# A change to a kernel

A Trainium2 kernel in raw Bass. Each change is traced through the code before it is run; then its result is given, and at the end why.

## The inputs

The reference program's inputs, by name, type and shape:

~~~text
r_user_idx: int32 [2048]
r_context_idx: int32 [2048, 3]
L0_rec_edge_index: int32 [2, 200000]
L0_rec_user_emb: float32 [12500, 64]
L0_rec_service_emb: float32 [12500, 64]
L0_rec_W1: float32 [64, 128]
L0_rec_att_src1: float32 [2, 64]
L0_rec_att_dst1: float32 [2, 64]
L0_rec_b1: float32 [128]
L0_rec_W2: float32 [128, 64]
L0_rec_att_src2: float32 [1, 64]
L0_rec_att_dst2: float32 [1, 64]
L0_rec_b2: float32 [64]
L0_rec_fc_w: float32 [256, 12500]
L0_rec_fc_b: float32 [12500]
~~~

## The kernel

This version passes the check below. Parts that the changes do not touch are left out, as marked.

~~~python
from contextlib import ExitStack, contextmanager
import numpy as np
import concourse.bass as bass
from concourse import mybir
F32 = mybir.dt.float32
F32R = mybir.dt.float32r
I32 = mybir.dt.int32
BF16 = mybir.dt.bfloat16
ALU = mybir.AluOpType
ACT = mybir.ActivationFunctionType
AX = mybir.AxisListType
P = 128
NODES = 12500
EDGES = 200000
D = 64
HEADS1, HEADS2 = 2, 1
BATCH = 2048
CTX = 3
SLOPE = 0.2
EPS = 1e-16
NEG = -1e30
NODE_BITS = 14
FIELD = (1 << NODE_BITS) - 1
NODE_AT = NODE_BITS + 1
TAG = 1 << (NODE_AT + NODE_BITS)
DUMMY = NODES << NODE_AT | TAG | 1
COLS = 2048
# ... lines 28 to 30 left out
IN_PARTS = 125
# ... lines 32 to 37 left out
ROWS = 64
GROUPS = 2 * (-(-(EDGES + NODES) // (P * ROWS * 2)))
TILES = GROUPS * ROWS
CHUNK = 4
CHUNKS = -(-(NODES + P) // (CHUNK * P))
ASKED = BATCH * CTX
WIDTH = CHUNKS * CHUNK * P
CHUNKS2 = -(-(ASKED + P) // (CHUNK * P))
WIDTH2 = CHUNKS2 * CHUNK * P
GRANULE = 4
ROWS2 = 32
PER_TILE = P // GRANULE
# ... lines 50 to 55 stand in the diff
LOADS = D + 1
ROW1 = LOADS + 2 * HEADS1
ROW2 = LOADS + 2 * HEADS2
class Mem:
    def __init__(self, nc, stack, stage):
        self.nc, self.stack, self.stage = nc, stack, stage
    def sbuf(self, name, shape, dtype=F32):
        return self.stack.enter_context(self.nc.sbuf_tensor(f"{self.stage}_{name}", shape, dtype))
    def psum(self, name, shape, dtype=F32):
        return self.stack.enter_context(self.nc.psum_tensor(f"{self.stage}_{name}", shape, dtype))
    def sem(self, name):
        return self.stack.enter_context(self.nc.semaphore(f"{self.stage}_{name}"))
class Steps:
    def __init__(self, eng, sem, base=0):
        self.eng, self.sem, self.base, self.n = eng, sem, base, 0
    def did(self, ins):
        ins.then_inc(self.sem, 1)
        self.n += 1
        return self.n
    def settle(self, n=None):
        self.eng.wait_ge(self.sem, self.base + (self.n if n is None else n))
    def then(self, ins):
        self.did(ins)
        self.settle()
def as_float(bits):
    return float(np.array(bits, np.int32).view(np.float32))
def weights_and_sort(nc, dram, keep):
    with ExitStack() as stack:
# ... lines 84 to 93 left out
        per = NODES // IN_PARTS
        table = m.sbuf("table", [IN_PARTS, per, ROW1])
        nodes = m.sbuf("nodes", [IN_PARTS, per, D])
# ... lines 97 to 105 left out
        turned = m.psum("turned", [P, COLS])
# ... lines 107 to 110 left out
        turned_nodes = [ps_w1t, ps_w2t]
# ... lines 112 to 128 left out
        ident = keep["ident"]
# ... lines 130 to 135 left out
        step = m.sem("step")
# ... lines 137 to 157 left out
        block = stack.enter_context(nc.Block())
        banks = COLS // BANK
        back_order = [b for h in range(banks // 2) for b in (banks // 2 + h, h)]
        def bank(b, size=BANK):
# ... lines 162 to 284 left out
            nc.tensor.matmul(ps_count[:, 1, 0:1], keep["before"][:, :], asked_until[:, P - 1:P], start=True, stop=True
                             ).then_inc(counted, 1)
# ... lines 287 to 317 left out
        def _(dve):
# ... lines 319 to 334 left out
                look.then(v.tensor_scalar(keep["before"][:, :], keep["lane"][:, :], part_float[:, 0:1], None,
                                          ALU.is_gt))
# ... lines 337 to 381 left out
            def exchange_then_turn(to, of, dist):
                for b in back_order:
                    a = pairs(of[:, bank(b)], dist)
                    compare(pairs(to[:, bank(b)], dist), a[LOW], a[HIGH], LOW, HIGH).then_inc(before_turn, 1)
# ... lines 386 to 392 left out
            def exchange_turned_back(to, n):
                for h in range(banks // 2):
                    dve.wait_ge(upper_ready, (n - 1) * (banks + banks // 2) + banks + h + 1)
                    dve.wait_ge(after_turn, (2 * n - 1) * banks + back_order.index(h) + 1)
# ... lines 397 to 400 left out
            for k in range(1, COL_BITS):
# ... lines 402 to 410 left out
                for j in reversed(range(k)):
# ... lines 412 to 420 left out
                    at, other = other, at
            for k in range(COL_BITS, COL_BITS + PART_BITS + 1):
                n = k - COL_BITS
                if n == 0:
                    mine.then(v.tensor_scalar(key_a[:, :], at[:, :], turn[:, 0:1], None, ALU.mult))
                    at = key_a
                else:
# ... lines 428 to 430 left out
                    of = turned
                    for j in reversed(range(n)):
                        to = key_b if (j % 2 == 0) else key_a
# ... lines 434 to 439 left out
                        of = to
                    if n == 1:
                        dve.sem_inc(before_turn, banks)
                    at = turned
                for j in reversed(range(COL_BITS)):
                    to = key_a if (at is not key_a) else key_b
                    if at is turned:
                        exchange_turned_back(to, n)
                    else:
                        exchange(to, at, 1 << j)
# ... lines 450 to 540 stand in the diff
        more = m.sbuf("more", [P, SHIFTS * GRANULE], I32)
        code = m.sbuf("code", [P, SHIFTS * GRANULE], I32)
        codes = m.sbuf("codes", [P, SHIFTS * GRANULE])
# ... lines 544 to 546 left out
        row = m.sbuf("row", [P, P])
# ... lines 548 to 550 left out
        loop = m.sbuf("loop", [P, P])
        first = m.sbuf("first", [P, 1])
        marks = m.sbuf("marks", [P, 3, P], BF16)
        turned = m.psum("turned", [P, 2, P])
        turned_first = m.psum("turned_first", [1, P])
        more_in = m.sem("more_in")
        step = m.sem("step")
        indexed = m.sem("indexed")
        turned_all = m.sem("turned_all")
        copied = m.sem("copied")
        marks_in = m.sem("marks_in")
        block = stack.enter_context(nc.Block())
        groups_in = P // ROWS2
        own = slice(GRANULE, GRANULE + P)
# ... lines 565 to 570 left out
        def _(sp):
            flat = dram["granules"].tensor
            for b in each_batch(sp):
                if b:
                    sp.wait_ge(copied, b)
                    sp.dma_start(more[:, :], bass.AP(tensor=flat, offset=b * P * P - GRANULE,
                                                     ap=[[P, P], [1, SHIFTS * GRANULE]])).then_inc(more_in, 16)
                sp.wait_ge(indexed, b + 1)
                for h in range(groups_in):
                    sp.dma_start(keep["marks2"][:, :, b * groups_in + h, :], marks[h * ROWS2:(h + 1) * ROWS2, :, :]
                                 ).then_inc(marks_in, 16)
                sp.wait_ge(marks_in, 16 * groups_in * (b + 1))
        @block.vector
        def _(dve):
            v = nc.vector
            mine = Steps(dve, step)
            for b in each_batch(dve):
                if b:
                    dve.wait_ge(more_in, 16 * b)
                    dve.wait_ge(marks_in, 16 * groups_in * b)
# ... lines 591 to 616 left out
                dve.sem_inc(indexed, 1)
                dve.wait_ge(turned_all, b + 1)
                tiles = slice(b * P, (b + 1) * P)
                mine.did(v.tensor_copy(keep["rows"][:, tiles], turned[:, 0, :]))
                mine.did(v.tensor_copy(keep["places"][:, tiles], turned[:, 1, :]))
                mine.then(v.tensor_copy(keep["window"][0:1, tiles], turned_first[:, :]))
                dve.sem_inc(copied, 1)
        @block.tensor
        def _(pe):
            for b in each_batch(pe):
                pe.wait_ge(indexed, b + 1)
                if b:
                    pe.wait_ge(copied, b)
                nc.tensor.transpose(turned[:, 0, :], row[:, :], keep["ident"][:, :])
                nc.tensor.transpose(turned[:, 1, :], place[:, :], keep["ident"][:, :])
                nc.tensor.transpose(turned_first[:, :], first[:, :], keep["ident"][:, :]).then_inc(turned_all, 1)
def clamp_indices(v, mine, idx, place, below):
    mine.then(v.tensor_copy(place[:, :], idx[:, :]))
# ... lines 635 to 641 stand in the diff
        x = scratch[:, n * COLS:(n + 1) * COLS]
        return x if dtype is F32 else x.bitcast(dtype)
    keys, low, edge, node = (wide(n, I32) for n in range(4))
    edges, nodes, asks, loops, others, state = (wide(n) for n in range(4, 10))
    until, need, own_row, row = wide(10), wide(11), wide(0), wide(4, I32)
    code, packed = wide(5, I32), wide(6, I32)
    room = scratch[:, 7 * COLS:12 * COLS].bitcast(BF16)
# ... lines 649 to 656 left out
    parts = m.sbuf("parts", [P, 4], BF16)
# ... lines 658 to 667 left out
    ps_parts = ps_choose[:, 8:8 + 4 * SHIFTS].rearrange("p (s c) -> p s c", c=4)
    ps_line = ps_choose[0:1, 256:256 + P]
    keys_in = m.sem("keys_in")
# ... lines 671 to 676 stand in the diff
    granules_out = m.sem("granules_out")
    counted = m.sem("counted")
    totals_ready = m.sem("totals_ready")
    onehots_ready = m.sem("onehots_ready")
    parts_ready = m.sem("parts_ready")
    bounds_ready = m.sem("bounds_ready")
    spread = m.sem("spread")
# ... lines 684 to 691 stand in the diff
        nc.gpsimd.iota(wanted[:, :], [[1, SHIFTS]], base=-1, channel_multiplier=PER_TILE,
                       allow_small_or_imprecise_dtypes=True).then_inc(consts, 1)
    def fetch(pool):
        pool.wait_ge(chosen_ready, 1)
        pool.wait_ge(granules_out, 16)
        for n in range(SHIFTS):
            nc.gpsimd.indirect_dma_start(
                keep["keys2"][:, n * GRANULE:(n + 1) * GRANULE], None, dram["granules"],
                bass.IndirectOffsetOnAxis(ap=keep["chosen"][:, n:n + 1], axis=0)).then_inc(chosen_in, 16)
        pool.wait_ge(chosen_in, 16 * SHIFTS)
    def tensor(pe):
        pe.wait_ge(scanned, 1)
        nc.tensor.matmul(ps_offset, keep["before"][:, :], until[:, COLS - 1:COLS], start=True, stop=True)
        nc.tensor.transpose(ps_line, state[:, COLS - 1:COLS], keep["ident"][:, :]).then_inc(turned, 1)
        pe.wait_ge(limited, 1)
        nc.tensor.matmul(ps_limit, line[0:1, 3, 0:P], keep["ones"][0:1, 0:1], start=True, stop=True).then_inc(turned, 1)
        pe.wait_ge(counted, 1)
        nc.tensor.matmul(ps_totals[:, 0:1], keep["before"][:, :], granules_until[:, per - 1:per], start=True, stop=True)
        nc.tensor.matmul(ps_totals[:, 1:2], keep["ones"][:, :], granules_until[:, per - 1:per], start=True, stop=True
                         ).then_inc(totals_ready, 1)
        pe.wait_ge(onehots_ready, 1)
        for n in range(SHIFTS):
            t = nc.tensor.matmul(ps_parts[:, n, :], above[:, n, :], parts[:, :], start=True, stop=True)
        t.then_inc(parts_ready, 1)
        for n in range(SHIFTS):
            if n >= SLOTS:
                pe.wait_ge(ranked, n - SLOTS + 1)
# ... lines 719 to 724 stand in the diff
            if n >= 2:
                act.wait_ge(ranked, n - 1)
            nc.scalar.activation(spare[:, n % 2, :], ps_free[n % SLOTS][:, :], ACT.Sign, bias=bounds[:, 0, n:n + 1], scale=-1.0,
                                 accum_out=counts[:, n:n + 1]).then_inc(ranked, 1)
    def vector(dve):
        v = nc.vector
        mine = Steps(dve, step)
        dve.wait_ge(keys_in, 16)
        mine.did(v.tensor_scalar(low, keys, (1 << NODE_AT) - 1, None, ALU.bitwise_and))
        mine.did(v.tensor_scalar(edge, keys, 1, FIELD, ALU.logical_shift_right, ALU.bitwise_and))
        mine.did(v.tensor_scalar(node, keys, NODE_AT, FIELD, ALU.logical_shift_right, ALU.bitwise_and))
        mine.settle()
        mine.did(v.tensor_scalar(asks, low, 0.0, None, ALU.is_equal))
# ... lines 738 to 749 stand in the diff
        mine.did(v.tensor_scalar(line[:, 1, 0:P], ps_line, 1.0, None, ALU.is_equal))
        mine.did(v.tensor_scalar(few[:, 0:1], ps_offset, 2.0, None, ALU.mult))
        mine.settle()
# ... lines 753 to 758 stand in the diff
        mine.did(v.tensor_copy(few[:, 1:2], ps_limit))
        mine.then(v.tensor_copy(row, own_row))
        mine.then(v.tensor_scalar(need, state, few[:, 1:2], few[:, 0:1], ALU.is_ge, ALU.add))
        mine.did(v.scalar_tensor_tensor(out=code, in0=until, scalar=2.0, in1=need, op0=ALU.mult, op1=ALU.add))
# ... lines 763 to 769 left out
        dve.sem_inc(packed_ready, 1)
        dve.sem_inc(counted, 1)
# ... lines 772 to 791 left out
        for n, to in enumerate((above, below)):
# ... lines 793 to 797 left out
        dve.sem_inc(onehots_ready, 1)
        dve.wait_ge(parts_ready, 1)
        mine.then(v.scalar_tensor_tensor(out=bounds[:, 1, :], in0=ps_parts[:, :, 0], scalar=64.0, in1=wanted[:, :],
                                         op0=ALU.mult, op1=ALU.subtract))
        mine.then(v.tensor_tensor(bounds[:, 1, :], ps_parts[:, :, 1], bounds[:, 1, :], ALU.add))
        mine.then(v.tensor_scalar(bounds[:, 0, :], bounds[:, 1, :], -1.0, 0.5 - centre, ALU.mult, ALU.add))
        dve.sem_inc(bounds_ready, 1)
        mine.did(v.tensor_copy(valid[:, :], ps_parts[:, :, 3]))
        mine.did(v.tensor_scalar(ids[:, :], ps_parts[:, :, 2], float(per), per / 2 - (GRANULES - 1), ALU.mult, ALU.add))
        mine.did(v.tensor_scalar(all_ids[:, :], wanted[:, :], 0.0, float(GRANULES), ALU.is_lt, ALU.mult))
# ... lines 808 to 814 stand in the diff
        mine.then(v.tensor_scalar(ids[:, :], ids[:, :], float(GRANULES - 1), few[:, 7:8], ALU.add, ALU.mult))
        mine.then(v.scalar_tensor_tensor(out=keep["chosen"][:, :], in0=all_ids[:, :], scalar=few[:, 5:6],
                                         in1=ids[:, :], op0=ALU.mult, op1=ALU.add))
        mine.then(v.scalar_tensor_tensor(out=few[:, 6:7], in0=few[:, 3:4], scalar=few[:, 7:8], in1=few[:, 5:6],
                                         op0=ALU.mult, op1=ALU.add))
        size_of = ROWS2 * PER_TILE
        mine.then(v.scalar_tensor_tensor(out=few_bits[:, 3:4], in0=few[:, 5:6], scalar=float(TILES * PER_TILE - 1),
                                         in1=few[:, 6:7], op0=ALU.mult, op1=ALU.add))
        mine.then(v.tensor_scalar(few_bits[:, 3:4], few_bits[:, 3:4], float(size_of - 1), None, ALU.add))
# ... lines 824 to 831 stand in the diff
@contextmanager
def only_if(eng, group, count):
    with eng.If(count > group):
# ... lines 835 to 848 stand in the diff
        both = 2 * heads
        width = LOADS + both
        fetched = m.sbuf("fetched", [P, 2 * rows, width])
        rows_now = m.sbuf("rows_now", [P, 2 * rows], I32)
        places_now = m.sbuf("places_now", [P, rows])
        weights_now = m.sbuf("weights_now", [P, heads, rows])
        onehot = m.sbuf("onehot", [P, SLOTS, heads, P])
        own_loop = m.sbuf("own_loop", [rows, heads, P])
        first = m.sbuf("first", [rows, P])
        last = m.sbuf("last", [rows, P])
# ... lines 859 to 869 left out
        weight = m.sbuf("weight", [rows, heads, P])
        old = m.sbuf("old", [1, heads])
        factor = m.sbuf("factor", [1, heads])
# ... lines 873 to 875 left out
        ps_sum = [m.psum(f"ps_sum{s}", [P, 512]) for s in range(SLOTS)]
        lane_close = ps_weights[:, 256:256 + P]
        turned_weights = ps_weights[:, 0:heads * rows].rearrange("p (h r) -> p h r", h=heads)
# ... lines 879 to 883 left out
        rows_copied = m.sem("rows_copied")
# ... lines 885 to 889 left out
        exponents_ready = m.sem("exponents_ready")
        weights_ready = m.sem("weights_ready")
        weights_turned = m.sem("weights_turned")
        weights_copied = m.sem("weights_copied")
        step = m.sem("step")
        lane_copied = m.sem("lane_copied")
        pe_passed = m.sem("pe_passed")
        pool_passed = m.sem("pool_passed")
# ... lines 898 to 904 stand in the diff
            if meanwhile:
# ... lines 906 to 915 stand in the diff
                            fetched[:, r, :], None, table,
                            bass.IndirectOffsetOnAxis(ap=rows_now[:, r:r + 1], axis=0)).then_inc(landed[half], 16)
            each_group(pool, 2, groups_most, always, count, two_groups)
            if meanwhile:
                meanwhile["fetch"](pool)
        if meanwhile:
            @block.sync
            def _(sp):
                meanwhile["sync"](sp)
        @block.tensor
        def _(pe):
            ident = keep["ident"]
            pe.sem_inc(summed, 2 * rows)
            if meanwhile:
                meanwhile["tensor"](pe)
            def two_groups(i):
                for half in range(2):
                    group = 2 * i + half
                    wait_alone(pe, landed[half], (i + 1) * (16 * rows), pe_passed)
# ... lines 935 to 938 left out
                    wait_alone(pe, tails_ready, group + 1, pe_passed)
# ... lines 940 to 944 left out
                    wait_alone(pe, carry_ready, group + 1, pe_passed)
                    nc.tensor.transpose(turned_carry[:, 0:both], carry[:, 0:rows], ident[0:both, 0:both])
                    nc.tensor.transpose(turned_carry[:, both:3 * heads], carry_back[:, 1:rows + 1],
                                        ident[0:heads, 0:heads]).then_inc(carry_turned, 1)
                    wait_alone(pe, weights_ready, group + 1, pe_passed)
                    for h in range(heads):
                        nc.tensor.transpose(turned_weights[:, h, :], weight[:, h, :], ident[0:rows, 0:rows])
                    nc.tensor.matmul(ps_factor, keep["ones"][0:1, 0:LOADS], factor[:, :], start=True, stop=True
                                     ).then_inc(weights_turned, 1)
                    for r in range(rows):
                        pe.wait_ge(onehot_ready, group * rows + (r + 1))
                        pe.wait_ge(added, group * rows + (r + 1))
                        nc.tensor.matmul(ps_sum[r % SLOTS][0:LOADS, 0:heads * P],
                                         fetched[:, half * rows + r, 0:LOADS],
                                         onehot[:, r % SLOTS].rearrange("p h c -> p (h c)"),
                                         start=True, stop=True).then_inc(summed, 1)
            each_group(pe, 2, groups_most, always, count, two_groups)
        @block.scalar
# ... lines 963 to 976 stand in the diff
            if meanwhile:
                meanwhile["vector"](dve)
            v.tensor_copy(lane_close, keep["lane"][:, :]).then_inc(lane_copied, 1)
# ... lines 980 to 986 stand in the diff
                mine = Steps(dve, step, group * steps)
                starts, ends = (marks[:, x, bass.ds(group, 1), :].rearrange("r o e -> r (o e)") for x in range(2))
                mine.did(v.tensor_tensor_scan(first[:, :], starts, starts, 0.0, ALU.min, ALU.min))
                mine.did(v.tensor_tensor_scan(last[:, ::-1], ends, ends, 0.0, ALU.min, ALU.min))
                dve.wait_ge(scores_turned, group + 1)
# ... lines 992 to 1011 left out
                dve.sem_inc(tails_ready, 1)
                dve.wait_ge(tails_turned, group + 1)
# ... lines 1014 to 1021 left out
                dve.sem_inc(carry_ready, 1)
                dve.wait_ge(carry_turned, group + 1)
# ... lines 1024 to 1049 left out
                dve.sem_inc(exponents_ready, 1)
                dve.wait_ge(weights_copied, group + 1)
                def add_run(q):
                    dve.wait_ge(summed, group * rows + (2 * rows + q + 1))
                    dve.wait_ge(added, group * rows + (SLOTS + q))
# ... lines 1055 to 1104 left out
        rows = m.sbuf("rows", [P, slots, CHUNK, ROW2])
# ... lines 1106 to 1111 left out
        pool_passed = m.sem("pool_passed")
# ... lines 1113 to 1118 left out
        rows_ready = m.sem("rows_ready")
        rows_copied = m.sem("rows_copied")
        ones_set = m.sem("ones_set")
        stored = [m.sem(f"stored{s}") for s in range(slots)]
        block = stack.enter_context(nc.Block())
        @block.gpsimd
        def _(pool):
            def step(i, k, j):
                if not (isinstance(i, int) and i < turn):
                    wait_alone(pool, divided, i - (turn - 1), pool_passed)
                for h in range(HEADS1):
                    pool.dma_start(inverse[h * D:(h + 1) * D, j, :],
                                   dram["inverses"][h:h + 1, bass.ds(i * size, size)].to_broadcast([D, size])
                                   ).then_inc(inverses_in[j], 16)
            pool.wait_ge(spread_out, 16)
            each_turn(pool, step)
# ... lines 1135 to 1184 left out
        def _(act):
            def copy_rows(i, k, j):
                slot = slot_of[j]
                act.wait_ge(rows_ready, i + 1)
                wait_past(act, stored[slot], 16 * chunks_in_slot_before(k, j))
                nc.scalar.copy(rows[:, slot, :, 0:D], ps_rows[slot][:, :, 0:D])
                nc.scalar.copy(rows[:, slot, :, LOADS:ROW2], ps_rows[slot][:, :, LOADS:ROW2]
                               ).then_inc(rows_copied, 1)
            def step(i, k, j):
                slot = slot_of[j]
                act.wait_ge(below_ready, i + 1)
                nc.scalar.activation(above[:, slot, :], mean[:, slot, :], ACT.Relu, bias=keep["b1"][:, 0:1])
                nc.scalar.activation(below[:, slot, :], below[:, slot, :], ACT.Exp).then_inc(parts_ready, 1)
                if not (isinstance(i, int) and i < 2):
                    copy_rows(i - 2, k - 1 if j < 2 else k, (j - 2) % turn)
            act.wait_ge(ones_set, 1)
            each_turn(act, step)
            copy_rows(CHUNKS - 2, turns - 1, turn - 2)
            copy_rows(CHUNKS - 1, turns - 1, turn - 1)
        @block.sync
        def _(sp):
            weights_row = acc[D:D + 1, :, :].rearrange("o h n -> o (h n)").rearrange("o (p c) -> o p c", p=P)
            sp.dma_start(spread[:, :], weights_row).then_inc(spread_in, 16)
            sp.wait_ge(inverted, 1)
            sp.dma_start(dram["inverses"].rearrange("h n -> (h n)").rearrange("(p c) -> p c", p=P), spread[:, :]
                         ).then_inc(spread_out, 16)
            table = dram["table2"].rearrange("(n b p) c -> p n b c", b=CHUNK, p=P)
            def step(i, k, j):
                sp.wait_ge(rows_copied, i + 1)
                sp.dma_start(table[:, bass.ds(i, 1)].rearrange("p o b c -> p (o b) c"), rows[:, slot_of[j], :, :]
                             ).then_inc(stored[slot_of[j]], 16)
            each_turn(sp, step)
            for s in range(slots):
                sp.wait_ge(stored[s], 16 * turns * slot_of.count(s))
# ... lines 1219 to 1224 left out
        rows = m.sbuf("rows", [P, slots, CHUNK, D])
        turned = [m.psum(f"turned{s}", [P, CHUNK, P]) for s in range(slots)]
# ... lines 1227 to 1230 left out
        rows_ready = m.sem("rows_ready")
        stored = [m.sem(f"stored{s}") for s in range(slots)]
        block = stack.enter_context(nc.Block())
        @block.tensor
        def _(pe):
            for i in range(CHUNKS2):
                if i >= slots:
                    pe.wait_ge(divided, i - slots + 1)
                for b in range(CHUNK):
                    at = (i * CHUNK + b) * P
                    t = nc.tensor.transpose(turned[i % slots][:, b, 0:LOADS], acc[:, 0, at:at + P],
                                            keep["ident"][0:LOADS, 0:LOADS])
                t.then_inc(part_turned, 1)
# ... lines 1244 to 1268 left out
        def _(sp):
            nodes = dram["nodes"].rearrange("(n b p) c -> p n b c", b=CHUNK, p=P)
            for i in range(CHUNKS2):
                sp.wait_ge(rows_ready, i + 1)
                sp.dma_start(nodes[:, i], rows[:, i % slots]).then_inc(stored[i % slots], 16)
            for s in range(slots):
                sp.wait_ge(stored[s], 16 * len(range(s, CHUNKS2, slots)))
def dense_layer(nc, dram, keep, out):
    with ExitStack() as stack:
        m = Mem(nc, stack, "dense")
        tiles = BATCH // P
        parts = CTX + 1
        deep = parts * D // P
        cols = 500
# ... lines 1283 to 1298 left out
        turned = [m.psum(f"turned{s}", [P, 2 * deep, P]) for s in range(2)]
# ... lines 1300 to 1304 left out
        step = m.sem("step")
# ... lines 1306 to 1315 left out
        block = stack.enter_context(nc.Block())
# ... lines 1317 to 1321 left out
        def _(sp):
            sp.dma_start(idx[:, :], dram["user_idx"].rearrange("(p t) -> p t", p=P)).then_inc(idx_in, 16)
            for s in range(pieces):
                sp.dma_start(raw[:, :, piece(s)], w_v[:, :, piece(s)]).then_inc(piece_in[s], 16)
            with sp.Fori(0, spans) as c:
                for t in range(tiles):
                    sp.wait_ge(biased, c * per_span + (t + 1) * pieces)
                    sp.dma_start(out_v[:, t, bass.ds(c * span, span)], results[:, t % ring, :]
                                 ).then_inc(stored[t % ring], 16)
            for s in range(ring):
                sp.wait_ge(stored[s], 16 * spans * tiles // ring)
# ... lines 1333 to 1405 left out
        def _(pool):
            pool.wait_ge(idx_ready, 1)
            for t in range(tiles):
                if t >= 2:
                    pool.wait_ge(x_turned, t - 1)
                for c in range(parts):
                    row = keep["ranks"][:, t * CTX + c - 1:t * CTX + c] if c else idx[:, t:t + 1]
                    nc.gpsimd.indirect_dma_start(
                        gathered[:, t % 2, c * D:(c + 1) * D], None, dram["nodes"] if c else dram["user"],
                        bass.IndirectOffsetOnAxis(ap=row, axis=0)).then_inc(landed[t % 2], 16)
        @block.tensor
        def _(pe):
            def turn_x(t):
                pe.wait_ge(landed[t % 2], 16 * parts * (t // 2 + 1))
# ... lines 1420 to 1425 left out
            def products(c, slot, first=False):
                if not first:
                    pe.wait_ge(w_split, (c + 1) * pieces)
                for t in range(tiles):
# ... lines 1430 to 1433 left out
                    for s in range(pieces):
# ... lines 1435 to 1438 left out
                        own = slice(t * P, (t + 1) * P)
# ... lines 1440 to 1461 left out
def declare(nc):
# ... lines 1463 to 1465 left out
    d = {"edges": a["L0_rec_edge_index"], "W1": a["L0_rec_W1"], "W2": a["L0_rec_W2"], "b1": a["L0_rec_b1"],
         "b2": a["L0_rec_b2"], "att_src1": a["L0_rec_att_src1"], "att_dst1": a["L0_rec_att_dst1"],
         "att_src2": a["L0_rec_att_src2"], "att_dst2": a["L0_rec_att_dst2"], "service": a["L0_rec_service_emb"],
# ... lines 1469 to 1476 stand in the diff
    return d
def program(nc, dram):
    with ExitStack() as stack:
        m = Mem(nc, stack, "all")
        keep = {
            "ident": m.sbuf("ident", [P, P]), "lane": m.sbuf("lane", [P, P]), "ones": m.sbuf("ones", [P, P]),
            "before": m.sbuf("before", [P, P]),
            "w1z": m.sbuf("w1z", [LOADS, HEADS1, P]),
            "w2ext": m.sbuf("w2ext", [P, ROW2]), "b1": m.sbuf("b1", [P, 1]), "b2": m.sbuf("b2", [P, D]),
            "ranks": m.sbuf("ranks", [P, ASKED // P], I32),
        }
        with ExitStack() as graph:
# ... lines 1489 to 1495 left out
                "keys2": m.sbuf("keys2", [P, SHIFTS * GRANULE], I32),
            }
            weights_and_sort(nc, dram, keep)
# ... lines 1499 to 1509 stand in the diff
            m = Mem(nc, graph, "graph2")
            keep["marks2"] = m.sbuf("marks2", [ROWS2, 3, GROUPS2, P], BF16)
            index_asked(nc, dram, keep)
            acc = m.sbuf("acc", [LOADS, HEADS2, WIDTH2])[:, :, :]
            sum_messages(nc, dram["table2"], keep, keep["marks2"], acc, HEADS2, "layer2", ROWS2, GROUPS2, P // ROWS2,
                         count=keep["asked_groups"][0:1, 0:1])
# ... lines 1516 to 1524 left out
~~~

## The check

Each version is built for the chip and then run in the instruction-level simulator with its race detector on. The run must end, and the outputs must be finite and agree with the reference within bounds. A version can fail by a data race, a semaphore race, a deadlock, NaN or inf, wrong values, a read of memory that it has not written, or a refusal by the build. The simulator fills memory that was never written with NaN and refuses most reads of bytes that still belong to an earlier tile.

## Change 1, to the kernel above

~~~diff
--- before.py
+++ after.py
@@ -50,6 +50,7 @@
 SHIFTS = PER_TILE + 2
 BATCHES2 = TILES // P
 GROUPS2 = TILES // ROWS2
+BLOCKS = TILES // P
 GRANULES = P * COLS // GRANULE
 REG_BATCH = 32
 SLOTS = 4
@@ -450,91 +451,90 @@
                     at = to
             assert at is key_a
             dve.sem_inc(sorted_keys, 1)
-def index_tiles(nc, dram, keep):
-    with ExitStack() as stack:
-        m = Mem(nc, stack, "index1")
-        keys = m.sbuf("keys", [ROWS, GROUPS, P + 2], I32)
-        node = m.sbuf("node", [ROWS, GROUPS, P + 2])
-        field = m.sbuf("field", [ROWS, GROUPS, P])
-        loop = m.sbuf("loop", [ROWS, GROUPS, P])
-        row = m.sbuf("row", [ROWS, GROUPS, P])
-        first = m.sbuf("first", [GROUPS, ROWS], I32)
-        turned = m.psum("turned", [P, 2, 2, ROWS])
-        turned_first = m.psum("turned_first", [GROUPS, ROWS])
-        keys_in = m.sem("keys_in")
-        step = m.sem("step")
-        rows_ready = m.sem("rows_ready")
-        turned_row = m.sem("turned_row")
-        copied = m.sem("copied")
-        nodes_ready = m.sem("nodes_ready")
-        turned_nodes = m.sem("turned_nodes")
-        first_ready = m.sem("first_ready")
-        window_out = m.sem("window_out")
-        window_in = m.sem("window_in")
-        block = stack.enter_context(nc.Block())
-        group = ROWS * P
-        @block.sync
-        def _(sp):
-            t = dram["keys"].tensor
-            for half in range(2):
-                n = GROUPS // 2
-                sp.dma_start(keys[:, half * n:(half + 1) * n],
-                             bass.AP(tensor=t, offset=half * n * group, ap=[[P, ROWS], [group, n], [1, P + 2]])
-                             ).then_inc(keys_in, 16)
-            sp.wait_ge(first_ready, 1)
-            sp.dma_start(dram["window"].rearrange("o (g r) -> (o g) r", g=GROUPS), first[:, :]).then_inc(window_out, 16)
-            sp.wait_ge(window_out, 16)
-            sp.dma_start(keep["window"][:, :], dram["window"]).then_inc(window_in, 16)
-            sp.wait_ge(window_in, 16)
-        @block.vector
-        def _(dve):
-            v = nc.vector
-            mine = Steps(dve, step)
-            starts, ends, others = (keep["marks"][:, x] for x in range(3))
-            dve.wait_ge(keys_in, 32)
-            mine.then(v.tensor_scalar(field[:, :, :].bitcast(I32), keys[:, :, 1:P + 1], 1, FIELD,
+def index_tiles(nc, dram, keep, m, scratch, ps_free, rows_now, rows_copied):
+    parts = [(0, 1), (1, BLOCKS)]
+    at = [6 * COLS]
+    def room(words):
+        at[0] += words
+        return scratch[:, at[0] - words:at[0]]
+    def tiles_of(x):
+        return x.rearrange("p (b e) -> p b e", b=BLOCKS)
+    keys = tiles_of(room(BLOCKS * (P + 2)).bitcast(I32))
+    node = tiles_of(room(BLOCKS * (P + 2)))
+    field, loop, row = (tiles_of(room(BLOCKS * P)) for _ in range(3))
+    marks = room(3 * BLOCKS * P // 2).bitcast(BF16).rearrange("p (x b e) -> p x b e", x=3, b=BLOCKS)
+    keys_in = [m.sem(f"keys_in{n}") for n in range(len(parts))]
+    step = m.sem("index_step")
+    rows_ready = m.sem("rows_ready")
+    rows_turned = m.sem("rows_turned")
+    rows_out = m.sem("rows_out")
+    places_out = m.sem("places_out")
+    marks_in = m.sem("marks_in")
+    def sync(sp):
+        t = dram["keys"].tensor
+        for n, (lo, hi) in enumerate(parts):
+            sp.dma_start(keys[:, lo:hi, :], bass.AP(tensor=t, offset=lo * P * P, ap=[[P, P], [P * P, hi - lo], [1, P + 2]])
+                         ).then_inc(keys_in[n], 16)
+    def sync_marks(sp):
+        sp.wait_ge(rows_ready, len(parts))
+        for half in range(2):
+            for x in range(3):
+                sp.dma_start(keep["marks"][:, x, half::2, :], marks[half * ROWS:(half + 1) * ROWS, x]
+                             ).then_inc(marks_in, 16)
+    def tensor(pe):
+        for n, (lo, hi) in enumerate(parts):
+            pe.wait_ge(rows_ready, n + 1)
+            for b in range(lo, hi):
+                if b >= SLOTS:
+                    pe.wait_ge(rows_out, b - SLOTS + 1)
+                    pe.wait_ge(places_out, b - SLOTS + 1)
+                to = ps_free[b % SLOTS]
+                nc.tensor.transpose(to[:, 0:P], row[:, b, :], keep["ident"][:, :])
+                nc.tensor.transpose(to[:, P:2 * P], loop[:, b, :], keep["ident"][:, :])
+                nc.tensor.transpose(to[0:1, 2 * P:3 * P], node[:, b, 1:2], keep["ident"][:, :]).then_inc(rows_turned, 1)
+    def scalar(act):
+        for b in range(BLOCKS):
+            act.wait_ge(rows_turned, b + 1)
+            nc.scalar.copy(keep["places"][:, b * P:(b + 1) * P], ps_free[b % SLOTS][:, P:2 * P]).then_inc(places_out, 1)
+        act.wait_ge(places_out, BLOCKS)
+    def vector(dve):
+        v = nc.vector
+        mine = Steps(dve, step)
+        for n, (lo, hi) in enumerate(parts):
+            keys_now, node_now, field_now, loop_now, row_now = (x[:, lo:hi, :] for x in (keys, node, field, loop, row))
+            starts, ends, others = (marks[:, x, lo:hi, :] for x in range(3))
+            own = node_now[:, :, 1:P + 1]
+            dve.wait_ge(keys_in[n], 16)
+            mine.then(v.tensor_scalar(field_now.bitcast(I32), keys_now[:, :, 1:P + 1], 1, FIELD,
                                       ALU.logical_shift_right, ALU.bitwise_and))
-            mine.then(v.tensor_scalar(keys[:, :, :], keys[:, :, :], NODE_AT, FIELD,
-                                      ALU.logical_shift_right, ALU.bitwise_and))
-            mine.did(v.tensor_copy(node[:, :, :], keys[:, :, :]))
-            mine.then(v.tensor_copy(row[:, :, :], field[:, :, :].bitcast(I32)))
-            dve.sem_inc(nodes_ready, 1)
-            own = node[:, :, 1:P + 1]
-            mine.did(v.tensor_tensor(starts, own, node[:, :, 0:P], ALU.not_equal))
-            mine.did(v.tensor_tensor(ends[:, :, ::-1], own, node[:, :, 2:P + 2], ALU.not_equal))
-            mine.then(v.tensor_scalar(loop[:, :, :], row[:, :, :], 0.0, None, ALU.is_equal))
+            mine.then(v.tensor_scalar(keys_now, keys_now, NODE_AT, FIELD, ALU.logical_shift_right, ALU.bitwise_and))
+            mine.did(v.tensor_copy(node_now, keys_now))
+            mine.then(v.tensor_copy(row_now, field_now.bitcast(I32)))
+            mine.then(v.tensor_scalar(loop_now, row_now, 0.0, None, ALU.is_equal))
+            mine.did(v.tensor_scalar(others, loop_now, -NEG, NEG, ALU.mult, ALU.add))
+            mine.then(v.scalar_tensor_tensor(out=field_now, in0=own, scalar=1.0, in1=loop_now, op0=ALU.add, op1=ALU.mult))
+            mine.did(v.scalar_tensor_tensor(out=row_now, in0=row_now, scalar=-1.0, in1=field_now,
+                                            op0=ALU.add, op1=ALU.add))
+            mine.did(v.tensor_tensor(loop_now, own, node_now[:, :, 1:2].to_broadcast([P, hi - lo, P]), ALU.subtract))
+            mine.did(v.tensor_tensor(starts, own, node_now[:, :, 0:P], ALU.not_equal))
+            mine.did(v.tensor_tensor(ends[:, :, ::-1], own, node_now[:, :, 2:P + 2], ALU.not_equal))
+            mine.settle()
             mine.did(v.tensor_scalar(starts, starts, NEG, None, ALU.mult))
             mine.did(v.tensor_scalar(ends, ends, NEG, None, ALU.mult))
-            mine.did(v.tensor_scalar(others, loop[:, :, :], -NEG, NEG, ALU.mult, ALU.add))
-            mine.then(v.scalar_tensor_tensor(out=field[:, :, :], in0=own, scalar=1.0, in1=loop[:, :, :],
-                                             op0=ALU.add, op1=ALU.mult))
-            mine.did(v.scalar_tensor_tensor(out=row[:, :, :], in0=row[:, :, :], scalar=-1.0, in1=field[:, :, :],
-                                            op0=ALU.add, op1=ALU.add))
-            mine.did(v.tensor_tensor(loop[:, :, :], own, node[:, :, 1:2].to_broadcast([ROWS, GROUPS, P]), ALU.subtract))
             mine.settle()
             dve.sem_inc(rows_ready, 1)
-            dve.wait_ge(turned_nodes, 1)
-            v.tensor_copy(first[:, :], turned_first[:, :]).then_inc(first_ready, 1)
-            for pair in range(GROUPS // 2):
-                dve.wait_ge(turned_row, pair + 1)
-                to = slice(2 * pair * ROWS, 2 * (pair + 1) * ROWS)
-                v.tensor_copy(keep["rows"][:, to].rearrange("p (b r) -> p b r", b=2), turned[:, 0])
-                v.tensor_copy(keep["places"][:, to].rearrange("p (b r) -> p b r", b=2),
-                              turned[:, 1]).then_inc(copied, 1)
-        @block.tensor
-        def _(pe):
-            pe.wait_ge(nodes_ready, 1)
-            nc.tensor.transpose(turned_first[:, :], node[:, :, 1], keep["ident"][0:ROWS, 0:ROWS]
-                                ).then_inc(turned_nodes, 1)
-            pe.wait_ge(rows_ready, 1)
-            for pair in range(GROUPS // 2):
-                if pair:
-                    pe.wait_ge(copied, pair)
-                for what, of in enumerate((row, loop)):
-                    for b in range(2):
-                        last = nc.tensor.transpose(turned[:, what, b], of[:, 2 * pair + b, :],
-                                                   keep["ident"][0:ROWS, 0:ROWS])
-                last.then_inc(turned_row, 1)
+            for b in range(lo, hi):
+                dve.wait_ge(rows_turned, b + 1)
+                of, cols = ps_free[b % SLOTS], slice(b * P, (b + 1) * P)
+                if b == 0:
+                    v.tensor_copy(rows_now[:, :], of[:, 0:P]).then_inc(rows_copied, 2)
+                else:
+                    v.tensor_copy(keep["rows"][:, cols], of[:, 0:P])
+                v.tensor_copy(keep["window"][0:1, cols], of[0:1, 2 * P:3 * P]).then_inc(rows_out, 1)
+        dve.wait_ge(rows_out, BLOCKS)
+    def marked(eng):
+        eng.wait_ge(marks_in, 16 * 6)
+    return {"sync": sync, "sync_marks": sync_marks, "tensor": tensor, "scalar": scalar, "vector": vector, "marked": marked}
 def index_asked(nc, dram, keep):
     with ExitStack() as stack:
         m = Mem(nc, stack, "index2")
@@ -635,7 +635,7 @@
     mine.then(v.tensor_scalar(below[:, :], place[:, :], 0.0, float(NODES), ALU.is_lt, ALU.mult))
     mine.then(v.tensor_tensor(place[:, :], place[:, :], below[:, :], ALU.add))
     mine.then(v.tensor_scalar(place[:, :], place[:, :], 0.0, float(NODES - 1), ALU.max, ALU.min))
-def choose_granules(nc, dram, keep, m, scratch, ps_free):
+def choose_granules(nc, dram, keep, m, scratch, ps_free, marked, clear):
     per = COLS // GRANULE
     centre = per // 2
     def wide(n, dtype=F32):
@@ -671,6 +671,8 @@
     step = m.sem("choose_step")
     consts = m.sem("consts")
     scanned = m.sem("scanned")
+    fields_ready = m.sem("fields_ready")
+    converted = m.sem("converted")
     turned = m.sem("turned")
     limited = m.sem("limited")
     packed_ready = m.sem("packed_ready")
@@ -684,8 +686,9 @@
     ranked = m.sem("ranked")
     chosen_ready = m.sem("chosen_ready")
     chosen_in = m.sem("chosen_in")
-    def sync(sp):
+    def sync_keys(sp):
         sp.dma_start(keys, dram["keys"][1:1 + P * COLS].rearrange("(p c) -> p c", p=P)).then_inc(keys_in, 16)
+    def sync_packed(sp):
         sp.wait_ge(packed_ready, 1)
         sp.dma_start(dram["granules"].rearrange("(p g) e -> p (g e)", p=P), packed).then_inc(granules_out, 16)
     def gpsimd(pool):
@@ -719,6 +722,9 @@
             nc.tensor.matmul(ps_free[n % SLOTS][:, :], above[:, n, :], centred[:, :], start=True, stop=True
                              ).then_inc(spread, 1)
     def scalar(act):
+        act.wait_ge(fields_ready, 1)
+        nc.scalar.copy(nodes, node).then_inc(converted, 1)
+        nc.scalar.copy(edges, edge).then_inc(converted, 1)
         act.wait_ge(bounds_ready, 1)
         for n in range(SHIFTS):
             act.wait_ge(spread, n + 1)
@@ -738,12 +744,12 @@
         mine.did(v.tensor_scalar(loops, low, 1.0, None, ALU.is_le))
         mine.did(v.tensor_scalar(others, low, 1.0, None, ALU.is_gt))
         mine.settle()
+        dve.sem_inc(fields_ready, 1)
+        marked(dve)
         mine.did(v.tensor_tensor_scan(state, others, asks, 0.5, ALU.mult, ALU.add))
         mine.did(v.tensor_tensor_scan(until, asks, asks, 0.0, ALU.add, ALU.max))
         mine.settle()
         dve.sem_inc(scanned, 1)
-        mine.did(v.tensor_copy(nodes, node))
-        mine.did(v.tensor_copy(edges, edge))
         mine.did(v.memset(line[:, 2, :], 0.0))
         dve.wait_ge(turned, 1)
         mine.did(v.tensor_scalar(line[:, 0, 0:P], ps_line, 0.5, None, ALU.is_equal))
@@ -753,6 +759,7 @@
         mine.then(v.tensor_tensor_scan(line[:, 2, 1:P + 1], line[:, 0, 0:P], line[:, 1, 0:P], 0.0, ALU.mult, ALU.add))
         mine.then(v.tensor_scalar(line[:, 3, 0:P], line[:, 2, 0:P], -0.5, 1.0, ALU.mult, ALU.add))
         dve.sem_inc(limited, 1)
+        dve.wait_ge(converted, 2)
         mine.then(v.scalar_tensor_tensor(out=own_row, in0=nodes, scalar=1.0, in1=loops, op0=ALU.add, op1=ALU.mult))
         mine.then(v.scalar_tensor_tensor(out=own_row, in0=edges, scalar=-1.0, in1=own_row, op0=ALU.add, op1=ALU.add))
         dve.wait_ge(turned, 2)
@@ -808,7 +815,12 @@
         mine.did(v.tensor_scalar(few[:, 7:8], few[:, 5:6], -1.0, 1.0, ALU.mult, ALU.add))
         mine.settle()
         mine.did(v.tensor_tensor(all_ids[:, :], all_ids[:, :], wanted[:, :], ALU.add))
+        dve.wait_ge(granules_out, 16)
+        last = 7 * COLS + SHIFTS * P
+        clear(dve, 0, 7 * COLS)
+        clear(dve, last, HEADS1 * WIDTH)
         dve.wait_ge(ranked, SHIFTS)
+        clear(dve, 7 * COLS, last)
         mine.then(v.scalar_tensor_tensor(out=ids[:, :], in0=counts[:, :], scalar=0.5, in1=ids[:, :],
                                          op0=ALU.mult, op1=ALU.add))
         mine.then(v.tensor_tensor(ids[:, :], ids[:, :], valid[:, :], ALU.mult))
@@ -824,8 +836,8 @@
         mine.then(v.tensor_scalar(keep["asked_groups"][:, :], few_bits[0:1, 3:4], size_of.bit_length() - 1, None,
                                   ALU.arith_shift_right))
         dve.sem_inc(chosen_ready, 1)
-        dve.wait_ge(granules_out, 16)
-    return {"sync": sync, "gpsimd": gpsimd, "fetch": fetch, "tensor": tensor, "scalar": scalar, "vector": vector}
+    return {"sync_keys": sync_keys, "sync_packed": sync_packed, "gpsimd": gpsimd, "fetch": fetch, "tensor": tensor,
+            "scalar": scalar, "vector": vector}
 def wait_alone(eng, sem, value, passed):
     eng.wait_ge(sem, value)
     eng.sem_inc(passed, 1)
@@ -835,14 +847,20 @@
         yield
     with eng.Else():
         eng.nop()
-def each_group(eng, per, most, always, count, body):
-    with eng.Fori(0, always // per) as i:
-        body(i)
+def each_group(eng, per, most, always, count, body, apart=False):
+    def run(first, end):
+        if apart and end == most:
+            with eng.Fori(first // per, end // per - 1) as i:
+                body(i)
+            body(end // per - 1, last=True)
+        else:
+            with eng.Fori(first // per, end // per) as i:
+                body(i)
+    run(0, always)
     if always < most:
         groups = eng.value_load(count, min_val=1, max_val=most)
         with only_if(eng, always, groups):
-            with eng.Fori(always // per, most // per) as i:
-                body(i)
+            run(always, most)
 def sum_messages(nc, table, keep, marks, acc, heads, stage, rows, groups_most, always, count=None, meanwhile=None):
     with ExitStack() as stack:
         m = Mem(nc, stack, stage)
@@ -898,7 +916,7 @@
         onehot_ready = m.sem("onehot_ready")
         summed = m.sem("summed")
         added = m.sem("added")
-        meanwhile = meanwhile(m, ps_sum) if meanwhile else {}
+        meanwhile = meanwhile(m, ps_sum, rows_now, rows_copied, added) if meanwhile else {}
         block = stack.enter_context(nc.Block())
         @block.gpsimd
         def _(pool):
@@ -906,10 +924,7 @@
                 meanwhile["gpsimd"](pool)
             def two_groups(i):
                 for half in range(2):
-                    pool.wait_ge(summed, (2 * i + half + 1) * rows)
-                    nc.gpsimd.tensor_copy(rows_now[:, half * rows:(half + 1) * rows],
-                                          keep["rows"][:, bass.ds((2 * i + half) * rows, rows)]
-                                          ).then_inc(rows_copied, 1)
+                    wait_alone(pool, summed, (2 * i + half + 1) * rows, pool_passed)
                     wait_alone(pool, rows_copied, 2 * i + half + 1, pool_passed)
                     for r in range(half * rows, (half + 1) * rows):
                         nc.gpsimd.indirect_dma_start(
@@ -963,14 +978,21 @@
         def _(act):
             if meanwhile:
                 meanwhile["scalar"](act)
-            def one_group(group):
-                act.wait_ge(exponents_ready, group + 1)
-                nc.scalar.activation(factor[:, :], old[:, :], ACT.Exp)
-                nc.scalar.activation(weight[:, :, :], z[:, :, :], ACT.Exp).then_inc(weights_ready, 1)
-                nc.scalar.copy(places_now[:, :], keep["places"][:, bass.ds(group * rows, rows)])
-                act.wait_ge(weights_turned, group + 1)
-                nc.scalar.copy(weights_now[:, :, :], turned_weights).then_inc(weights_copied, 1)
-            each_group(act, 1, groups_most, always, count, one_group)
+            else:
+                nc.scalar.copy(rows_now[:, :], keep["rows"][:, 0:2 * rows]).then_inc(rows_copied, 2)
+            def two_groups(i, last=False):
+                for half in range(2):
+                    group = 2 * i + half
+                    act.wait_ge(exponents_ready, group + 1)
+                    nc.scalar.activation(factor[:, :], old[:, :], ACT.Exp)
+                    nc.scalar.activation(weight[:, :, :], z[:, :, :], ACT.Exp).then_inc(weights_ready, 1)
+                    nc.scalar.copy(places_now[:, :], keep["places"][:, bass.ds(group * rows, rows)])
+                    if not last:
+                        nc.scalar.copy(rows_now[:, half * rows:(half + 1) * rows],
+                                       keep["rows"][:, bass.ds((group + 2) * rows, rows)]).then_inc(rows_copied, 1)
+                    act.wait_ge(weights_turned, group + 1)
+                    nc.scalar.copy(weights_now[:, :, :], turned_weights).then_inc(weights_copied, 1)
+            each_group(act, 2, groups_most, always, count, two_groups, apart=True)
         @block.vector
         def _(dve):
             v = nc.vector
@@ -980,7 +1002,8 @@
             dve.wait_ge(lane_copied, 1)
             v.memset(carry[:, :], NEG)
             v.memset(carry_back[:, :], NEG)
-            v.memset(acc, 0.0).then_inc(added, SLOTS)
+            if not meanwhile:
+                v.memset(acc, 0.0).then_inc(added, SLOTS)
             dve.wait_ge(added, SLOTS)
             steps = 24 + 6 * heads
             def one_group(group):
@@ -1469,8 +1492,7 @@
          "user": a["L0_rec_user_emb"], "fc_w": a["L0_rec_fc_w"], "fc_b": a["L0_rec_fc_b"],
          "user_idx": a["r_user_idx"], "ctx_idx": a["r_context_idx"]}
     d["out"] = nc.dram_tensor("out", [BATCH, NODES], F32, kind="ExternalOutput").ap()
-    for name, shape, dt in (("keys", [1 + P * COLS], I32), ("window", [1, TILES], I32),
-                            ("granules", [GRANULES, GRANULE], I32), ("rank_of", [P * P, 1], I32),
+    for name, shape, dt in (("keys", [1 + P * COLS], I32), ("granules", [GRANULES, GRANULE], I32), ("rank_of", [P * P, 1], I32),
                             ("table1", [LOOP_PARTS * P, ROW1], F32),
                             ("inverses", [HEADS1, WIDTH], F32), ("table2", [WIDTH, ROW2], F32), ("nodes", [WIDTH2, D], F32)):
         d[name] = nc.dram_tensor(name, shape, dt, kind="Internal").ap()
@@ -1499,11 +1521,30 @@
             with ExitStack() as one:
                 m = Mem(nc, one, "graph1")
                 keep["marks"] = m.sbuf("marks", [ROWS, 3, GROUPS, P], BF16)
-                index_tiles(nc, dram, keep)
                 whole = m.sbuf("acc", [P, HEADS1, WIDTH])
                 acc = whole[0:LOADS, :, :]
-                def meanwhile(inner, ps_free):
-                    return choose_granules(nc, dram, keep, inner, whole[:, :, :].rearrange("p h n -> p (h n)"), ps_free)
+                def meanwhile(inner, ps_free, rows_now, rows_copied, added):
+                    scratch = whole[:, :, :].rearrange("p h n -> p (h n)")
+                    def clear(dve, lo, hi):
+                        nc.vector.memset(scratch[0:LOADS, lo:hi], 0.0).then_inc(added, 2 if lo == 0 else 1)
+                    index = index_tiles(nc, dram, keep, inner, scratch, ps_free, rows_now, rows_copied)
+                    choose = choose_granules(nc, dram, keep, inner, scratch, ps_free, index["marked"], clear)
+                    def sync(sp):
+                        index["sync"](sp)
+                        choose["sync_keys"](sp)
+                        index["sync_marks"](sp)
+                        choose["sync_packed"](sp)
+                    def tensor(pe):
+                        index["tensor"](pe)
+                        choose["tensor"](pe)
+                    def scalar(act):
+                        index["scalar"](act)
+                        choose["scalar"](act)
+                    def vector(dve):
+                        index["vector"](dve)
+                        choose["vector"](dve)
+                    return {"sync": sync, "gpsimd": choose["gpsimd"], "fetch": choose["fetch"], "tensor": tensor,
+                            "scalar": scalar, "vector": vector}
                 sum_messages(nc, dram["table1"], keep, keep["marks"], acc, HEADS1, "layer1", ROWS, GROUPS, GROUPS,
                              meanwhile=meanwhile)
                 update_nodes(nc, dram, keep, acc)
~~~

### Trace

1. Hunks in order.
- Constant `BLOCKS` = 13. With GROUPS = 26 and TILES = 1664, this is 128-tile blocks.
- `index_tiles` loses its own block. It becomes a dict of engine parts working in `scratch` from word 6·COLS = 12288 and in the four `ps_free` banks, with new semaphores `keys_in0/1`, `rows_turned`, `rows_out`, `places_out`, `marks_in`.
- `choose_granules`: int-to-float copies move to ScalarE (`fields_ready`, `converted`), `sync` is split, `marked` and `clear` are added, the final `granules_out` wait moves earlier.
- `each_group` gains `apart`, which peels the last trip.
- `sum_messages`: `rows_now` is written by ScalarE (or by the index part) instead of GpSimd, and the `acc` memset is conditional.
- `dram["window"]` is dropped; `program` merges the parts.

2. Scratch layout. `whole` gives 2·12800 = 25600 words per partition. Index part: keys 12288–13978, node –15668, field –17332, loop –18996, row –20660, marks (2496 words) –23156. It fits. The choose part has keys/low/edge/node at 0–8192, edges 8192, nodes 10240, asks 12288, loops 14336, others 16384, state 18432, until 20480, need 22528. Do asks, loops, others and state overwrite bytes still in use? They lie on index keys, node, field, loop and row. PE reads node, loop and row, and VectorE has waited `rows_turned` to 13 before its choose part. The first overlap with marks is `until` (20480–22528), and `marked(dve)` waits 16·6 before it. Six DMAs each add 16. That overlap is ordered.

3. Key loads. The last element read is 12·16384 + 127·128 + 129 = 212993, within 262145. Part 0 fills block 0, part 1 blocks 1–12, each on its own semaphore, so no count can be met by the other's increments.

4. Marks. Tile b·128 + half·64 + r equals group 2b+half, row r. The destination `keep["marks"][:, x, half::2, :]` is [64, 13, 128], as is the source. Every group is written. SP waits `rows_ready` ≥ 2, after VectorE's `mine.settle()`. Values and order within the arithmetic are the old ones; each overwritten operand (loop, field, row) has a `then` before its reuse.

5. PE loop by hand. b=0 needs `rows_ready` 1. b=1–3 take banks 1–3 after `rows_ready` 2. b=4 takes bank 0 after `rows_out` ≥ 1 and `places_out` ≥ 1; b=12 waits for 9 of each. VectorE increments `rows_out` once per block, ScalarE `places_out` once, so nothing waits circularly. The node transpose puts [128,1] into [1,128] in the same bank. Each transpose overwrites, so clearing bits in the shared bank harms nothing.

6. Do two engines meet in a bank? After `rows_turned` b+1, VectorE reads `of[:, 0:P]` and ScalarE reads `ps_free[b % SLOTS][:, P:2 * P]`, same bank and quadrants, with nothing between them. The Trainium skill's PSUM page says a ScalarE read against a VectorE read there raises PSUM_COLLISION on the chip. No bytes are written by either, and the columns are disjoint, so it is no conflict of data. Whether the simulator's detector objects to two reads is not shown. This stays open as a hazard.

7. Bank reuse by the choose part. Its first four `ps_free` matmuls have no wait of their own. PE passes `onehots_ready` first; VectorE sent that after `converted` ≥ 2, and ScalarE reaches the conversions only after `act.wait_ge(places_out, BLOCKS)`. VectorE itself waited `rows_out` 13. All index reads are finished.

8. Conversions. ScalarE writes nodes and edges after `fields_ready`, issued after a settle of edge and node. `own_row` waits for both copies; `row` and `code` overlay edges and nodes later. I32 values below 2^24 stay exact in fp32.

9. `clear` pieces: 0–14336, then `last` = 14336 + 34·128 = 18688 to 25600, then 14336–18688. No gap; increments 2+1+1 = SLOTS, which satisfies the kept wait on `added`. The first piece covers `packed`, read by the DMA whose `granules_out` is awaited. `until` and `state` at the top were read by PE before `turned` 2. The middle piece is 4352 words, the size of two bf16 [34,128] arrays, matching `above` and `below`; PE's reads of `above` end before `ranked` 34. Whether `centred` or `spare` lies in `room` beyond 18688 is in left-out lines and cannot be judged.

10. `rows_now`, layer 1. Block 0's copy fills 128 columns, groups 0 and 1, with +2; GpSimd waits ≥ 1 and ≥ 2. `keep["rows"]` columns 0–127 stay unwritten; is anything reading them? ScalarE reads from `(group + 2) * rows` ≥ 128, so no printed layer 1 read touches them. Overwriting a half after `exponents_ready` group+1 is safe: VectorE's exponents follow PE's scores, which follow `landed[half]`, so the gather that used those offsets has finished.

11. Loop ends. Layer 1: Fori(0,12) then body 12 with `last`. The greatest read is columns (23+2)·64 to 1664, exactly the end. Increments total 2+24 = 26, the last GpSimd wait is 26. Layer 2: Fori(0,2), then in the If Fori(2,25) and body 25. Without the If, groups 4 and 5 are prefetched from columns 128–191, which layer 1 wrote, and go unused. With it, increments total 2+50 = 52. Layer 2 starts from `keep["rows"][:, 0:64]`, written in `index_asked`. GpSimd's `summed` wait keeps its old values.

12. Engine queues for deadlock. SP: index loads, `sync_keys`, marks (needs `rows_ready` 2), packed. VectorE: index, choose, with `marked` after `rows_ready` 2 and `granules_out` after `packed_ready`. ScalarE: places, conversions, ranking. PE: index, then choose. Each wait's producer lies earlier in its own or another queue; no cycle.

13. Legality. GpSimd loses a copy and touches no PSUM; the PSUM outputs are fp32; the DMAs are SBUF/DRAM only. `window` is now filled by VectorE, under the same name and row, before `index_asked`.

14. Weighing. No certain fault follows from the printed lines. The riskiest access is the paired bank read of step 6, followed by the early clear past word 18688. For overwritten data, `marked(dve)` and `dve.wait_ge(converted, 2)` close the orders. The forecast is that the version passes, with a bank conflict report as the main alternative.

Verdict before the run: it passes the check (chance of passing: 68 in 100).

### Result

The version failed with a data race.

~~~text
PsumBankConflict: PSUM bank conflict (core 0): DVE READ(layer1_ps_sum0) and the earlier Activation READ(layer1_ps_sum0) both use PSUM bank 3, partitions 0-31, and nothing orders them: the earlier instruction is Activation instruction #63 and engine DVE is only synchronized with Activation instructions through #62.
Prior Instruction I-3136 : ACT TensorCopy wait:S[layer1_rows_turned]>=1 out=[dt.float32@graph_places_set:[[1664, 128], [1, 128]]] in=[dt.float32@layer1_ps_sum0_set+128:[[512, 128], [1, 128]]]  update:S[layer1_places_out]++1
Current Instruction I-3356 : DVE TensorCopy out=[dt.int32@layer1_rows_now_set:[[128, 128], [1, 128]]] in=[dt.float32@layer1_ps_sum0_set:[[512, 128], [1, 128]]]  update:S[layer1_rows_copied]+=2
  Fi
~~~

## Trying a fix

Step 6 found it: the message's Activation #63 (I-3136) is block 0's `places` copy, and I-3356 is VectorE's `rows_now` copy, both reading `layer1_ps_sum0`, bank 3. ScalarE must wait for block b's `rows_out`, whose last increment follows all VectorE reads there.

~~~diff
--- before.py
+++ after.py
@@ -496,4 +496,5 @@
         for b in range(BLOCKS):
             act.wait_ge(rows_turned, b + 1)
+            act.wait_ge(rows_out, b + 1)
             nc.scalar.copy(keep["places"][:, b * P:(b + 1) * P], ps_free[b % SLOTS][:, P:2 * P]).then_inc(places_out, 1)
         act.wait_ge(places_out, BLOCKS)
~~~

Each ScalarE read now follows both VectorE reads of its block, and PE already waits for `rows_out` and `places_out` before reusing that bank. VectorE never waits for `places_out`, so no wait cycle arises; counts and space stay unchanged. The remaining risk is a hidden second fault, chiefly the early clear past word 18688 over left-out tiles in `room`. The version should pass. Chance of passing: 85 in 100.

The patched version passed the check.

The run confirms the wait: each ScalarE copy now starts after its block's VectorE reads, and the bank conflict is gone; the patched version was not run on a chip. It cures the fault, giving up the overlap of ScalarE's copy with VectorE's two copies of the same block. "VectorE never waits for `places_out`" holds for direct waits: from block 4 it waits through PE, still without a cycle. The forecast's worry about `room` rested on left-out lines.

## Why change 1 failed

The deciding rule is the Trainium skill's PSUM page: a ScalarE read and a VectorE read of one bank and quadrant collide, even at disjoint columns. On a chip, colliding reads mostly return wrong data, so harm comes when they overlap in time. Before the change VectorE alone copied `turned[:, 0]`, `turned[:, 1]` and `turned_first` out, so its own queue kept those reads apart.

The trace in hindsight. Step 6 found the exact pair and the rule, then discounted them: "No bytes are written by either, and the columns are disjoint, so it is no conflict of data." The page it cites counts reads against reads as collisions, and the check reports one as a data race. Step 14 then demoted this to an alternative, and its "No certain fault follows from the printed lines" is false: the printed waits already left the pair unordered.

Step 4's claim that the order is the old one does not hold for `starts` and `ends`: their compares now come after the rewrites of `row` and `loop`. They read only `node`, so the values stand. Step 9 leans on the size of `above` and `below`, whose declarations are not printed.

Step 14's other worry, the early clear past word 18688, is unchanged in the patched version, which the check accepts.

To carry over. When any two of TensorE, ScalarE and VectorE use one PSUM bank, check that their accesses to each quadrant of it are ordered, even if both only read and the columns are disjoint.
